# Start-up phase reworked: input and projection-weight loads on the sync queue, on-chip weight casts, regrouped value matmuls and a shorter layer-norm root refinement

A Trainium2 kernel in raw Bass for eight cores, reviewed for correctness before it was run.

## The reference

~~~python
import numpy as np
import jax
import jax.numpy as jnp
def _softmax(x, axis=-1):
    return jax.nn.softmax(x, axis=axis)
def _gelu(x):
    return jax.nn.gelu(x, approximate=True)
def _silu(x):
    return jax.nn.silu(x)
def _sigmoid(x):
    return jax.nn.sigmoid(x)
def _layernorm(x, axis=-1, eps=1e-5):
    m = jnp.mean(x, axis=axis, keepdims=True)
    v = jnp.var(x, axis=axis, keepdims=True)
    return (x - m) / jnp.sqrt(v + eps)
def _scatter_add(tgt, idx, src, axis=0):
    return tgt.at[idx].add(src)
def _segment_sum(src, seg, n):
    return jax.ops.segment_sum(src, seg, n)
kernel_name = 'mk_prb_d1_jaxref_1024_ac2e21'
def setup_inputs(seed: int = 0):
    np.random.seed(seed)
    _w = jnp.asarray
    def _L0_attn_setup():
        import math
        import jax, jax.numpy as jnp
        import numpy as np
        NUM_HEADS = 8
        ATTN_STD = np.array([1.0, 2.0, 4.0, 8.0, 1.0, 2.0, 4.0, 8.0], dtype=np.float32)
        ATTN_OFFSET = np.array([-1.0, -2.0, -4.0, -8.0, -1.0, -2.0, -4.0, -8.0], dtype=np.float32)
        def _gaussian_attn_weights(qlen, dtype):
            stds = jnp.asarray(ATTN_STD, dtype=dtype)[:, None, None]
            offs = jnp.asarray(ATTN_OFFSET, dtype=dtype)[:, None, None]
            q = jnp.arange(qlen, dtype=dtype)[None, :, None]
            k = jnp.arange(qlen, dtype=dtype)[None, None, :]
            dist = k - q - offs
            inv_norm = 1.0 / (stds * math.sqrt(2.0 * math.pi))
            return inv_norm * jnp.exp(-0.5 * (dist / stds) ** 2)
        key = jax.random.key(seed)
        k1, k2, k3 = jax.random.split(key, 3)
        B, L, D = (2, 2048, 1024)
        values = jax.random.normal(k1, (B, L, D), dtype=jnp.float32)
        input_weights = 0.02 * jax.random.normal(k2, (D, D), dtype=jnp.float32)
        output_weight = 0.02 * jax.random.normal(k3, (D, D), dtype=jnp.float32)
        return {'values': values, 'input_weights': input_weights, 'output_weight': output_weight}
    _L0_attn_in = _L0_attn_setup()
    def _L0_ffn_setup():
        import jax, jax.numpy as jnp
        import numpy as np
        B, S, D = (4, 2048, 1024)
        N_EXPERTS, EXPERT_SIZE = (16, 256)
        WIDTH = N_EXPERTS * EXPERT_SIZE
        key = jax.random.key(seed)
        k_x, k_w1, k_w2, k_g = jax.random.split(key, 4)
        x = jax.random.normal(k_x, (B, S, D), dtype=jnp.float32)
        w1 = jax.random.normal(k_w1, (D, WIDTH), dtype=jnp.float32) / np.sqrt(D).astype(np.float32)
        b1 = jnp.zeros((WIDTH,), dtype=jnp.float32)
        w2 = jax.random.normal(k_w2, (WIDTH, D), dtype=jnp.float32) / np.sqrt(WIDTH).astype(np.float32)
        b2 = jnp.zeros((D,), dtype=jnp.float32)
        return {'x': x, 'w1': w1, 'b1': b1, 'w2': w2, 'b2': b2}
    _L0_ffn_in = _L0_ffn_setup()
    _d = {
        "L0_attn_values": _L0_attn_in["values"],
        "L0_attn_input_weights": _L0_attn_in["input_weights"],
        "L0_attn_output_weight": _L0_attn_in["output_weight"],
        "L0_ffn_w1": _L0_ffn_in["w1"],
        "L0_ffn_b1": _L0_ffn_in["b1"],
        "L0_ffn_w2": _L0_ffn_in["w2"],
        "L0_ffn_b2": _L0_ffn_in["b2"],
    }
    _x0 = _d["L0_attn_values"]
    _d["L0_attn_values"] = jax.random.normal(jax.random.fold_in(jax.random.key(seed), 1), (4, 4096, 1024), dtype=_x0.dtype)
    del _x0
    return _d
def reference(L0_attn_values, L0_attn_input_weights, L0_attn_output_weight, L0_ffn_w1, L0_ffn_b1, L0_ffn_w2, L0_ffn_b2):
    def _L0_attn_ref(values, input_weights, output_weight):
        import math
        import jax, jax.numpy as jnp
        import numpy as np
        NUM_HEADS = 8
        ATTN_STD = np.array([1.0, 2.0, 4.0, 8.0, 1.0, 2.0, 4.0, 8.0], dtype=np.float32)
        ATTN_OFFSET = np.array([-1.0, -2.0, -4.0, -8.0, -1.0, -2.0, -4.0, -8.0], dtype=np.float32)
        def _gaussian_attn_weights(qlen, dtype):
            stds = jnp.asarray(ATTN_STD, dtype=dtype)[:, None, None]
            offs = jnp.asarray(ATTN_OFFSET, dtype=dtype)[:, None, None]
            q = jnp.arange(qlen, dtype=dtype)[None, :, None]
            k = jnp.arange(qlen, dtype=dtype)[None, None, :]
            dist = k - q - offs
            inv_norm = 1.0 / (stds * math.sqrt(2.0 * math.pi))
            return inv_norm * jnp.exp(-0.5 * (dist / stds) ** 2)
        B, L, D = values.shape
        H = NUM_HEADS
        pd = D // H
        v = values @ input_weights.T
        v = v.reshape(B, L, H, pd).transpose(0, 2, 1, 3)
        probs = _gaussian_attn_weights(L, values.dtype)
        attended = jnp.einsum('hqk,bhkd->bhqd', probs, v)
        attended = attended.transpose(0, 2, 1, 3).reshape(B, L, D)
        return attended @ output_weight.T
    def _L0_ffn_ref(x, w1, b1, w2, b2):
        import jax, jax.numpy as jnp
        import numpy as np
        B, S, D = (4, 2048, 1024)
        N_EXPERTS, EXPERT_SIZE = (16, 256)
        WIDTH = N_EXPERTS * EXPERT_SIZE
        h = jax.nn.relu(jnp.einsum('bsd,dw->bsw', x, w1) + b1)
        return jnp.einsum('bsw,wd->bsd', h, w2) + b2
    x = L0_attn_values
    xn = _layernorm(x, axis=-1)
    x = x + _L0_attn_ref(xn, L0_attn_input_weights, L0_attn_output_weight) + _L0_ffn_ref(xn, L0_ffn_w1, L0_ffn_b1, L0_ffn_w2, L0_ffn_b2)
    return x
~~~

## The kernel before

This version passed the check below.

~~~python
import math
import numpy as np
import concourse.bass as bass
import concourse.mybir as mybir
from concourse.bass_utils import run_bass_kernel_spmd
F32 = mybir.dt.float32
BF16 = mybir.dt.bfloat16
AF = mybir.ActivationFunctionType
ALU = mybir.AluOpType
B, S, D, WID, NH = 4, 4096, 1024, 4096, 8
EPS = 1e-5
OWN = 2048
NT = 17
TOK = NT * 128
NO = 16
STD = [1.0, 2.0, 4.0, 8.0]
OFF = [-1.0, -2.0, -4.0, -8.0]
REACH = [16, 30, 62, 124]
PCOL = [128 + 2 * r for r in REACH]
POFF = [sum(PCOL[:k]) for k in range(4)]
GW = PCOL[3]
BASE = 16512
ACC_AT = 0
XN_AT = ACC_AT + 16 * 4096
WIN_AT = XN_AT + 8 * TOK * 2
V_AT = WIN_AT + 16384
ATT_AT = V_AT + NT * 2048
WOUT_AT = ATT_AT + 32768
MISC_AT = WOUT_AT + 16384
NPIECE = 4
PW = WID // NPIECE
PB = PW // 128
VORDER = [(0, 0, 256), (1, 0, 256), (0, 256, 256), (1, 256, 256), (2, 0, 256), (2, 256, 256),
          (0, 512, 256), (1, 512, 256), (2, 512, 256), (3, 0, 256), (3, 256, 256), (3, 512, 256),
          (0, 768, 256), (1, 768, 256), (2, 768, 256), (3, 768, 256)]
XT = 9
NP = 5
NSLOT = 6
VORDER += [(t, gq * 512, 512) for t in range(4, NT) for gq in range(2)]
NF2 = 32 * NPIECE + 1
def out_group(g2):
    if g2 >= NF2 - 2:
        return NO - 1, 512 + 256 * (g2 - (NF2 - 2)), 256
    o, gq = divmod(g2 % 32, 2)
    return o, gq * 512, 512
ROOT_BEHIND = {16: 7, 17: 8, 19: 9, 20: 10, 21: 11, 22: 12, 23: 13, 25: 14, 26: 15, 27: 16}
def groups_of(t):
    return max(i for i, g in enumerate(VORDER) if g[0] <= t) + 1
def build_nc():
    nc = bass.Bass("TRN2", target_bir_lowering=False)
    xp = nc.dram_tensor("xp", [TOK, D], F32, kind="ExternalInput").ap()
    w1 = nc.dram_tensor("w1", [D, WID], F32, kind="ExternalInput").ap()
    w2 = nc.dram_tensor("w2", [WID, D], F32, kind="ExternalInput").ap()
    wint = nc.dram_tensor("wint", [4, 2, 128, 1024], F32, kind="ExternalInput").ap()
    woutt = nc.dram_tensor("woutt", [D, D], F32, kind="ExternalInput").ap()
    small = nc.dram_tensor("small", [128, 36], F32, kind="ExternalInput").ap()
    b2t = nc.dram_tensor("b2t", [128, D], F32, kind="ExternalInput").ap()
    out = nc.dram_tensor("out", [OWN, D], F32, kind="ExternalOutput").ap()
    def at(name, cols, dt, off):
        return nc.alloc_sbuf_tensor_at(name, [128, cols], dt, offset=BASE + off).ap()
    acc = [at(f"acc{i}", 1024, F32, ACC_AT + i * 4096) for i in range(NO)]
    xn = at("xn", 8 * TOK, BF16, XN_AT)
    win_sb = at("win_sb", 8192, BF16, WIN_AT)
    vt = at("vt", NT * 1024, BF16, V_AT)
    att = at("att", 8 * OWN, BF16, ATT_AT)
    wout_sb = at("wout_sb", 8192, BF16, WOUT_AT)
    xntm = [at(f"xntm{i}", 1024, BF16, ATT_AT + (0, 2048, 4096, 6144, 28672, 30720)[i]) for i in range(NSLOT)]
    g0 = at("g0", GW, F32, ATT_AT + 8192)
    psq = [at(f"psq{k}", PCOL[k], F32, ATT_AT + 12288 + k * 1536) for k in range(4)]
    xh = at("xh", 1024, F32, ATT_AT + 24576)
    w1p = [at(f"w1p{i}", 8 * PW, BF16, (WIN_AT, V_AT + 16384)[i]) for i in range(2)]
    w2p = [at(f"w2p{i}", PB * 1024, BF16, (V_AT, ATT_AT + 16384)[i]) for i in range(2)]
    hid = [at(f"hid{i}", PB * 512, BF16, ATT_AT + i * 8192) for i in range(2)]
    b2_sb = at("b2_sb", 1024, F32, MISC_AT)
    prob = at("prob", sum(PCOL), BF16, MISC_AT + 4096)
    id_sb = at("id_sb", 128, BF16, MISC_AT + 6144)
    small_sb = at("small_sb", 36, F32, MISC_AT + 6400)
    one_sb = at("one_sb", 1, F32, MISC_AT + 7680)
    eps_sb = at("eps_sb", 1, F32, MISC_AT + 7744)
    lninv = at("lninv", 4, F32, MISC_AT + 7776)
    pre_sb = at("pre_sb", 1, F32, MISC_AT + 7712)
    st6 = [at(f"st6{i}", 12, F32, MISC_AT + 6592 + i * 64) for i in range(2)]
    mv = at("mv", 2 * NT, F32, MISC_AT + 6720)
    ve = at("ve", NT, F32, MISC_AT + 6880)
    rs = at("rs", NT, F32, MISC_AT + 6976)
    nw = at("nw", NT, F32, MISC_AT + 7072)
    i0 = at("i0", 128, F32, MISC_AT + 7168)
    def xin(t):
        return acc[t] if t < NO else xh
    pb = [nc.alloc_psum_tensor(f"pb{i}", [128, 512], F32).ap() for i in range(8)]
    ptr = [pb[6 + i].bitcast(BF16) for i in range(2)]
    sem = nc.alloc_semaphore
    s_x = [sem(f"s_x{i}") for i in range(NT)]
    s_i0, s_id, s_one, s_small, s_b2 = sem("s_i0"), sem("s_id"), sem("s_one"), sem("s_small"), sem("s_b2")
    s_win = [sem(f"s_win{i}") for i in range(4)]
    s_wout = sem("s_wout")
    s_w1 = [sem(f"s_w1{i}") for i in range(2)]
    s_w2 = [sem(f"s_w2{i}") for i in range(2)]
    s_iota, s_prob, s_step = sem("s_iota"), sem("s_prob"), sem("s_step")
    s_var, s_r0, s_root, s_xn = sem("s_var"), sem("s_r0"), sem("s_root"), sem("s_xn")
    s_xt, s_xfm = sem("s_xt"), sem("s_xfm")
    s_xd = [sem(f"s_xd{t}") for t in range(XT, NT)]
    s_vmm, s_vev = sem("s_vmm"), sem("s_vev")
    s_amm, s_ata, s_atd = sem("s_amm"), sem("s_ata"), sem("s_atd")
    s_omm, s_xb, s_y = sem("s_omm"), sem("s_xb"), sem("s_y")
    s_f1, s_relu, s_f2, s_fin = sem("s_f1"), sem("s_relu"), sem("s_f2"), sem("s_fin")
    s_o = sem("s_o")
    with nc.Block() as block:
        @block.sync
        def _(sync):
            sync.dma_start(xin(0)[:, :], xp[0:128, :]).then_inc(s_x[0], 16)
            sync.wait_ge(s_x[6], 16)
            sync.dma_start(small_sb[:, :], small[:, :]).then_inc(s_small, 16)
            sync.wait_ge(s_x[NT - 1], 16)
            for t in range(XT, NT):
                sync.wait_ge(s_xn, t + 1)
                sync.dma_start_transpose(
                    xn.rearrange("p (c n) -> p c n", c=8)[:, :, t * 128:(t + 1) * 128],
                    xntm[t % NSLOT][:, :]).then_inc(s_xd[t - XT], 16)
            sync.wait_ge(s_wout, 16)
            sync.dma_start(b2_sb[:, :], b2t[:, :]).then_inc(s_b2, 16)
            for g2 in range(32 * (NPIECE - 1), NF2):
                o, col, n = out_group(g2)
                sync.wait_ge(s_fin, g2 + 1)
                sync.dma_start(out[o * 128:(o + 1) * 128, col:col + n],
                               acc[o][:, col:col + n]).then_inc(s_o, 16)
            sync.wait_ge(s_o, 16 * (NF2 - 32 * (NPIECE - 1)))
            sync.nop()
        @block.gpsimd
        def _(g):
            def load_x(t):
                g.dma_start(xin(t)[:, :], xp[t * 128:(t + 1) * 128, :]).then_inc(s_x[t], 16)
            def load_win(q):
                g.dma_start(win_sb.rearrange("p (q h n) -> p q h n", q=4, h=2)[:, q, :, :],
                            wint[q].rearrange("h p n -> p h n")).then_inc(s_win[q], 16)
            load_x(1)
            load_win(0)
            g.iota(i0[:, :], pattern=[[-1, 128]], base=0, channel_multiplier=1,
                   allow_small_or_imprecise_dtypes=True).then_inc(s_i0, 1)
            load_x(2)
            load_win(1)
            load_x(3)
            load_win(2)
            load_x(4)
            load_win(3)
            for t in range(5, NT):
                load_x(t)
            g.iota(g0[:, :], pattern=[[-1, GW]], base=REACH[3], channel_multiplier=1,
                   allow_small_or_imprecise_dtypes=True).then_inc(s_iota, 1)
            def root(t):
                r, q, ve1 = rs[:, t:t + 1], nw[:, t:t + 1], ve[:, t:t + 1]
                g.wait_ge(s_r0, t + 1)
                done = 4 * (t - NP)
                g.tensor_scalar(ve1, mv[:, 2 * t + 1:2 * t + 2], float(np.float32(EPS)), None,
                                op0=ALU.add).then_inc(s_step, 1)
                g.tensor_tensor(q, r, r, op=ALU.mult).then_inc(s_step, 1)
                g.wait_ge(s_step, done + 2)
                g.tensor_tensor(q, q, ve1, op=ALU.mult).then_inc(s_step, 1)
                g.wait_ge(s_step, done + 3)
                g.tensor_scalar(q, q, -0.5, 1.5, op0=ALU.mult, op1=ALU.add).then_inc(s_step, 1)
                g.wait_ge(s_step, done + 4)
                g.tensor_tensor(r, r, q, op=ALU.mult).then_inc(s_root, 1)
            for t in range(NP, NT):
                root(t)
            g.wait_ge(s_xd[NT - 1 - XT], 16)
            g.dma_start(wout_sb.rearrange("p (c n) -> p c n", c=8),
                        woutt.rearrange("(c p) n -> p c n", p=128)).then_inc(s_wout, 16)
            def load_w1(p):
                g.dma_start(
                    w1p[p % 2].rearrange("p (c n) -> p c n", c=8),
                    w1.rearrange("(c p) n -> p c n", p=128)[:, :, p * PW:(p + 1) * PW]
                ).then_inc(s_w1[p % 2], 16)
            def load_w2(p):
                g.dma_start(
                    w2p[p % 2].rearrange("p (c n) -> p c n", c=PB),
                    w2.rearrange("(c p) n -> p c n", p=128)[:, p * PB:(p + 1) * PB, :]
                ).then_inc(s_w2[p % 2], 16)
            g.wait_ge(s_amm, 24)
            load_w1(0)
            g.wait_ge(s_amm, 32)
            load_w2(0)
            g.wait_ge(s_b2, 16)
            for o in range(NO):
                g.wait_ge(s_y, 2 * (o + 1))
                g.tensor_tensor(acc[o][:, :], acc[o][:, :], b2_sb[:, :], op=ALU.add).then_inc(s_xb, 1)
            g.wait_ge(s_omm, 32)
            load_w1(1)
            load_w2(1)
            for p in range(2, NPIECE):
                g.wait_ge(s_f1, 4 * PB * (p - 1))
                load_w1(p)
                g.wait_ge(s_f2, 32 * (p - 1))
                load_w2(p)
        @block.tensor
        def _(pe):
            def transposes(t):
                pe.wait_ge(s_xn, t + 1)
                if t >= 2:
                    pe.wait_ge(s_xfm, t - 1)
                for dc in range(8):
                    mm = pe.transpose(ptr[t % 2][:, dc * 128:(dc + 1) * 128],
                                      xntm[t % NSLOT][:, dc * 128:(dc + 1) * 128], id_sb[:, :])
                mm.then_inc(s_xt, 1)
            def values(i):
                t, col, n = VORDER[i]
                q, nq = col // 256, n // 256
                if t < XT:
                    pe.wait_ge(s_xfm, t + 1)
                else:
                    pe.wait_ge(s_xd[t - XT], 16)
                if t == 0:
                    pe.wait_ge(s_win[q], 16)
                if i >= 4:
                    pe.wait_ge(s_vev, i - 3)
                for dc in range(8):
                    mm = pe.matmul(
                        pb[i % 4][:, 0:n],
                        xn[:, dc * TOK + t * 128:dc * TOK + (t + 1) * 128],
                        win_sb.rearrange("p (q c n) -> p q c n", q=4, c=8)[:, q:q + nq, dc, :],
                        start=(dc == 0), stop=(dc == 7))
                mm.then_inc(s_vmm, 1)
            def attend(c):
                pe.wait_ge(s_vev, groups_of(4 * c + 4))
                if c == 0:
                    pe.wait_ge(s_prob, 4)
                for h in range(NH):
                    a = 8 * c + h
                    k, r = h % 4, REACH[h % 4]
                    if a >= 4:
                        pe.wait_ge(s_ata if a % 2 == 0 else s_atd, a // 2 - 1)
                    tiles = [t for t in range(4 * c - 1, 4 * c + 5) if t >= 0]
                    for t in tiles:
                        left = 128 * t - r
                        lo, hi = max(512 * c, left), min(512 * c + 512, left + PCOL[k])
                        mm = pe.matmul(
                            pb[4 + a % 4][:, lo - 512 * c:hi - 512 * c],
                            vt[:, t * 1024 + h * 128:t * 1024 + (h + 1) * 128],
                            prob[:, POFF[k] + lo - left:POFF[k] + hi - left],
                            start=(t == tiles[0]), stop=(t == tiles[-1]), skip_group_check=True)
                    mm.then_inc(s_amm, 1)
            def project(c):
                pe.wait_ge(s_ata, 4 * (c + 1))
                pe.wait_ge(s_atd, 4 * (c + 1))
                if c == 0:
                    pe.wait_ge(s_wout, 16)
                    pe.wait_ge(s_vev, len(VORDER))
                for og in range(8 * c, 8 * c + 8):
                    o, gq = divmod(og, 2)
                    if og >= 4:
                        pe.wait_ge(s_y, og - 3)
                    for h in range(NH):
                        mm = pe.matmul(
                            pb[og % 4][:, :],
                            att[:, h * OWN + o * 128:h * OWN + (o + 1) * 128],
                            wout_sb[:, h * 1024 + gq * 512:h * 1024 + (gq + 1) * 512],
                            start=(h == 0), stop=(h == 7))
                    mm.then_inc(s_omm, 1)
            def widen(p, c):
                for b in range(PB):
                    g1 = (4 * p + c) * PB + b
                    if g1 == 0:
                        pe.wait_ge(s_ata, 16)
                        pe.wait_ge(s_atd, 16)
                    if g1 >= 4:
                        pe.wait_ge(s_relu, g1 - 3)
                    if c == 0 and b == 0:
                        pe.wait_ge(s_w1[p % 2], 16 * (p // 2 + 1))
                    for dc in range(8):
                        col = dc * PW + b * 128
                        mm = pe.matmul(
                            pb[4 + g1 % 4][:, :], w1p[p % 2][:, col:col + 128],
                            xn[:, dc * TOK + c * 512:dc * TOK + (c + 1) * 512],
                            start=(dc == 0), stop=(dc == 7))
                    mm.then_inc(s_f1, 1)
            def narrow(p, c):
                i = 4 * p + c
                pe.wait_ge(s_relu, PB * (i + 1))
                if c == 0:
                    pe.wait_ge(s_w2[p % 2], 16 * (p // 2 + 1))
                for g2 in range(8 * i, NF2 if i == 4 * NPIECE - 1 else 8 * i + 8):
                    o, col, n = out_group(g2)
                    tt = o % 4
                    if g2 == 0:
                        pe.wait_ge(s_y, 32)
                    if g2 >= 4:
                        pe.wait_ge(s_fin, g2 - 3)
                    for b in range(PB):
                        mm = pe.matmul(
                            pb[g2 % 4][:, 0:n],
                            hid[i % 2][:, b * 512 + tt * 128:b * 512 + (tt + 1) * 128],
                            w2p[p % 2][:, b * 1024 + col:b * 1024 + col + n],
                            start=(b == 0), stop=(b == PB - 1))
                    mm.then_inc(s_f2, 1)
            def warm(n):
                for _ in range(n):
                    pe.matmul(pb[5][:, 0:128], id_sb[:, :], id_sb[:, :], start=True, stop=True)
            pe.wait_ge(s_id, 1)
            warm(44)
            transposes(0)
            warm(36)
            values(0)
            transposes(1)
            warm(14)
            values(1)
            warm(14)
            values(2)
            transposes(2)
            for i in range(3, 7):
                values(i)
            transposes(3)
            for i in range(7, 12):
                values(i)
            transposes(4)
            for i in range(12, 16):
                values(i)
            for t in range(4, NT):
                values(2 * t + 8)
                if t + 1 < XT:
                    transposes(t + 1)
                values(2 * t + 9)
            attend(0)
            attend(1)
            attend(2)
            project(0)
            attend(3)
            project(1)
            project(2)
            project(3)
            widen(0, 0)
            for i in range(4 * NPIECE):
                if i + 1 < 4 * NPIECE:
                    widen(*divmod(i + 1, 4))
                narrow(*divmod(i, 4))
        @block.vector
        def _(v):
            def stats(t):
                v.wait_ge(s_x[t], 16)
                v.bn_stats(st6[t % 2][:, 0:6], xin(t)[:, 0:512])
                v.bn_stats(st6[t % 2][:, 6:12], xin(t)[:, 512:1024])
                v.drain()
                if t >= NP:
                    v.bn_aggr(mv[:, 2 * t:2 * t + 2], st6[t % 2][:, :]).then_inc(s_var, 1)
                    return
                v.bn_aggr(mv[:, 2 * t:2 * t + 2], st6[t % 2][:, :])
                v.drain()
                v.tensor_scalar(ve[:, t:t + 1], mv[:, 2 * t + 1:2 * t + 2], float(np.float32(EPS)),
                                None, op0=ALU.add).then_inc(s_var, 1)
            def normalise(t):
                r, q = rs[:, t:t + 1], nw[:, t:t + 1]
                if t >= NP:
                    v.wait_ge(s_root, t - NP + 1)
                else:
                    v.wait_ge(s_r0, t + 1)
                    v.scalar_tensor_tensor(q, r, ve[:, t:t + 1], r, op0=ALU.mult, op1=ALU.mult)
                    v.drain()
                    v.tensor_scalar(q, q, -0.5, 1.5, op0=ALU.mult, op1=ALU.add)
                    v.drain()
                    v.tensor_mul(r, r, q)
                    v.drain()
                if NSLOT <= t < XT + NSLOT:
                    v.wait_ge(s_xt, t - NSLOT + 1)
                elif t >= XT + NSLOT:
                    v.wait_ge(s_xd[t - NSLOT - XT], 16)
                v.tensor_scalar(xntm[t % NSLOT][:, :], xin(t)[:, :], mv[:, 2 * t:2 * t + 1], r,
                                op0=ALU.subtract, op1=ALU.mult).then_inc(s_xn, 1)
            def att_odd(c):
                for a in range(8 * c + 1, 8 * c + 8, 2):
                    v.wait_ge(s_amm, a + 1)
                    col = (a % 8) * OWN + c * 512
                    v.tensor_copy(att[:, col:col + 512], pb[4 + a % 4][:, :]).then_inc(s_atd, 1)
            def residual(c):
                for og in range(8 * c, 8 * c + 8):
                    o, gq = divmod(og, 2)
                    dst = acc[o][:, gq * 512:(gq + 1) * 512]
                    v.wait_ge(s_omm, og + 1)
                    v.tensor_tensor(dst, pb[og % 4][:, :], dst, op=ALU.add).then_inc(s_y, 1)
            v.memset(eps_sb[:, :], float(np.float32(EPS)))
            for k in range(4):
                v.memset(lninv[:, k:k + 1], -math.log(STD[k] * math.sqrt(2.0 * math.pi)))
            v.memset(one_sb[:, :], 1.0).then_inc(s_one, 1)
            v.wait_ge(s_i0, 1)
            v.tensor_scalar(id_sb[:, :], i0[:, :], 0.0, None, op0=ALU.is_equal).then_inc(s_id, 1)
            for t in range(5):
                stats(t)
                normalise(t)
            stats(5)
            for t in range(5, NT):
                if t + 1 < NT:
                    stats(t + 1)
                normalise(t)
            att_odd(0)
            att_odd(1)
            att_odd(2)
            residual(0)
            att_odd(3)
            residual(1)
            residual(2)
            residual(3)
            for g2 in range(NF2):
                o, col, n = out_group(g2)
                dst = acc[o][:, col:col + n]
                if g2 < 32 and col == 0:
                    v.wait_ge(s_xb, o + 1)
                v.wait_ge(s_f2, g2 + 1)
                v.tensor_tensor(dst, pb[g2 % 4][:, 0:n], dst, op=ALU.add).then_inc(s_fin, 1)
        @block.scalar
        def _(sc):
            def rstd(t):
                r = rs[:, t:t + 1]
                sc.wait_ge(s_var, t + 1)
                if t >= NP:
                    sc.activation(r, mv[:, 2 * t + 1:2 * t + 2], AF.Ln, bias=eps_sb[:, 0:1])
                else:
                    sc.activation(r, ve[:, t:t + 1], AF.Ln)
                sc.drain()
                sc.activation(r, r, AF.Exp, scale=-0.5).then_inc(s_r0, 1)
            def xn_out(t):
                sc.wait_ge(s_xt, t + 1)
                sc.copy(xn.rearrange("p (c n) -> p c n", c=8)[:, :, t * 128:(t + 1) * 128],
                        ptr[t % 2][:, :].rearrange("p (c n) -> p c n", c=8)).then_inc(s_xfm, 1)
            def value_out(i):
                t, col, n = VORDER[i]
                sc.wait_ge(s_vmm, i + 1)
                sc.copy(vt[:, t * 1024 + col:t * 1024 + col + n], pb[i % 4][:, 0:n]).then_inc(s_vev, 1)
            def kernel_row(k):
                lo = REACH[3] - REACH[k]
                if k == 0:
                    sc.wait_ge(s_iota, 1)
                    sc.wait_ge(s_small, 16)
                sc.activation(psq[k][:, :], g0[:, lo:lo + PCOL[k]], AF.Square,
                              bias=one_sb[:, 0:1], scale=small_sb[:, 32 + k:33 + k])
                sc.drain()
                sc.activation(prob[:, POFF[k]:POFF[k] + PCOL[k]], psq[k][:, :], AF.Exp,
                              bias=lninv[:, k:k + 1], scale=-0.5).then_inc(s_prob, 1)
            def att_even(c):
                for a in range(8 * c, 8 * c + 8, 2):
                    sc.wait_ge(s_amm, a + 1)
                    col = (a % 8) * OWN + c * 512
                    sc.copy(att[:, col:col + 512], pb[4 + a % 4][:, :]).then_inc(s_ata, 1)
            sc.wait_ge(s_one, 1)
            sc.activation(pre_sb[:, :], one_sb[:, :], AF.Ln)
            rstd(0)
            xn_out(0)
            rstd(1)
            value_out(0)
            xn_out(1)
            rstd(2)
            value_out(1)
            value_out(2)
            xn_out(2)
            value_out(3)
            rstd(3)
            for i in range(4, 7):
                value_out(i)
            xn_out(3)
            value_out(7)
            rstd(4)
            for i in range(8, 12):
                value_out(i)
            xn_out(4)
            rstd(5)
            value_out(12)
            value_out(13)
            rstd(6)
            value_out(14)
            value_out(15)
            for t in range(4, NT):
                value_out(2 * t + 8)
                if t + 1 < XT:
                    xn_out(t + 1)
                if 2 * t + 8 in ROOT_BEHIND:
                    rstd(ROOT_BEHIND[2 * t + 8])
                value_out(2 * t + 9)
                if 2 * t + 9 in ROOT_BEHIND:
                    rstd(ROOT_BEHIND[2 * t + 9])
                if 10 <= t < 14:
                    kernel_row(t - 10)
            for c in range(4):
                att_even(c)
            sc.wait_ge(s_small, 16)
            for g1 in range(4 * NPIECE * PB):
                i, b = divmod(g1, PB)
                blk = (i // 4) * PB + b
                sc.wait_ge(s_f1, g1 + 1)
                sc.activation(hid[i % 2][:, b * 512:(b + 1) * 512], pb[4 + g1 % 4][:, :], AF.Relu,
                              bias=small_sb[:, blk:blk + 1]).then_inc(s_relu, 1)
    return nc
_NC_CACHE = None
def kernel(L0_attn_values, L0_attn_input_weights, L0_attn_output_weight,
           L0_ffn_w1, L0_ffn_b1, L0_ffn_w2, L0_ffn_b2):
    global _NC_CACHE
    x = np.asarray(L0_attn_values, dtype=np.float32)
    wint = np.asarray(L0_attn_input_weights, dtype=np.float32).T.reshape(2, 4, 128, 4, 256)
    wint = np.ascontiguousarray(wint.transpose(3, 0, 2, 1, 4)).reshape(4, 2, 128, 1024)
    woutt = np.ascontiguousarray(np.asarray(L0_attn_output_weight, dtype=np.float32).T)
    w1 = np.ascontiguousarray(np.asarray(L0_ffn_w1, dtype=np.float32))
    w2 = np.ascontiguousarray(np.asarray(L0_ffn_w2, dtype=np.float32))
    b1 = np.asarray(L0_ffn_b1, dtype=np.float32)
    b2 = np.asarray(L0_ffn_b2, dtype=np.float32)
    b2t = np.ascontiguousarray(np.broadcast_to(b2[None, :], (128, D)))
    if _NC_CACHE is None:
        _NC_CACHE = build_nc()
    nc = _NC_CACHE
    in_maps = []
    for c in range(8):
        b = c // 2
        if c % 2 == 0:
            xp = np.ascontiguousarray(x[b, :TOK])
            sgn = 1.0
        else:
            xp = np.ascontiguousarray(x[b, S - TOK:][::-1])
            sgn = -1.0
        small = np.empty((128, 36), dtype=np.float32)
        small[:, :32] = b1.reshape(32, 128).T
        small[:, 32:] = [sgn / std for std in STD]
        in_maps.append(dict(xp=xp, w1=w1, w2=w2, wint=wint, woutt=woutt,
                            small=small, b2t=b2t))
    res = run_bass_kernel_spmd(nc, in_maps, core_ids=list(range(8)))
    outp = np.empty((B, S, D), dtype=np.float32)
    for c in range(8):
        b = c // 2
        o = res.results[c]["out"]
        if c % 2 == 0:
            outp[b, :OWN] = o
        else:
            outp[b, OWN:] = o[::-1]
    return outp
~~~

## The change

The change moves the activation and input-weight loads from the software DMA queue to the sync engine's hardware queue. The fp32 weights land in staging tiles `wst`, laid over memory that is idle early on, and ScalarE and VectorE each cast half of every quarter to bf16. The first four value tiles use fewer, wider matmul groups, and the per-engine schedules are reordered to match. The Newton step for the reciprocal root is folded into three `tensor_scalar` operations, so ScalarE can start its logarithm straight from the variance.

~~~diff
--- before.py
+++ after.py
@@ -29,11 +29,12 @@
 MISC_AT = WOUT_AT + 16384
 NPIECE = 4
 PW = WID // NPIECE
 PB = PW // 128
-VORDER = [(0, 0, 256), (1, 0, 256), (0, 256, 256), (1, 256, 256), (2, 0, 256), (2, 256, 256),
-          (0, 512, 256), (1, 512, 256), (2, 512, 256), (3, 0, 256), (3, 256, 256), (3, 512, 256),
-          (0, 768, 256), (1, 768, 256), (2, 768, 256), (3, 768, 256)]
+VORDER = [(0, 0, 256), (1, 0, 256), (0, 256, 256), (1, 256, 256), (2, 0, 512),
+          (0, 512, 256), (1, 512, 256), (2, 512, 256), (3, 0, 512),
+          (0, 768, 256), (1, 768, 256), (2, 768, 256), (3, 512, 512)]
+NV4 = len(VORDER)
 XT = 9
 NP = 5
 NSLOT = 6
 VORDER += [(t, gq * 512, 512) for t in range(4, NT) for gq in range(2)]
@@ -42,9 +43,9 @@
     if g2 >= NF2 - 2:
         return NO - 1, 512 + 256 * (g2 - (NF2 - 2)), 256
     o, gq = divmod(g2 % 32, 2)
     return o, gq * 512, 512
-ROOT_BEHIND = {16: 7, 17: 8, 19: 9, 20: 10, 21: 11, 22: 12, 23: 13, 25: 14, 26: 15, 27: 16}
+ROOT_BEHIND = {13: 7, 14: 8, 16: 9, 17: 10, 18: 11, 19: 12, 20: 13, 22: 14, 23: 15, 24: 16}
 def groups_of(t):
     return max(i for i, g in enumerate(VORDER) if g[0] <= t) + 1
 def build_nc():
     nc = bass.Bass("TRN2", target_bir_lowering=False)
@@ -67,8 +68,9 @@
     xntm = [at(f"xntm{i}", 1024, BF16, ATT_AT + (0, 2048, 4096, 6144, 28672, 30720)[i]) for i in range(NSLOT)]
     g0 = at("g0", GW, F32, ATT_AT + 8192)
     psq = [at(f"psq{k}", PCOL[k], F32, ATT_AT + 12288 + k * 1536) for k in range(4)]
     xh = at("xh", 1024, F32, ATT_AT + 24576)
+    wst = [at(f"wst{q}", 2048, F32, (WOUT_AT, WOUT_AT + 8192, V_AT + 18432, V_AT + 26624)[q]) for q in range(4)]
     w1p = [at(f"w1p{i}", 8 * PW, BF16, (WIN_AT, V_AT + 16384)[i]) for i in range(2)]
     w2p = [at(f"w2p{i}", PB * 1024, BF16, (V_AT, ATT_AT + 16384)[i]) for i in range(2)]
     hid = [at(f"hid{i}", PB * 512, BF16, ATT_AT + i * 8192) for i in range(2)]
     b2_sb = at("b2_sb", 1024, F32, MISC_AT)
@@ -92,8 +94,9 @@
     sem = nc.alloc_semaphore
     s_x = [sem(f"s_x{i}") for i in range(NT)]
     s_i0, s_id, s_one, s_small, s_b2 = sem("s_i0"), sem("s_id"), sem("s_one"), sem("s_small"), sem("s_b2")
     s_win = [sem(f"s_win{i}") for i in range(4)]
+    s_wa, s_wd = sem("s_wa"), sem("s_wd")
     s_wout = sem("s_wout")
     s_w1 = [sem(f"s_w1{i}") for i in range(2)]
     s_w2 = [sem(f"s_w2{i}") for i in range(2)]
     s_iota, s_prob, s_step = sem("s_iota"), sem("s_prob"), sem("s_step")
@@ -107,10 +110,24 @@
     s_o = sem("s_o")
     with nc.Block() as block:
         @block.sync
         def _(sync):
-            sync.dma_start(xin(0)[:, :], xp[0:128, :]).then_inc(s_x[0], 16)
-            sync.wait_ge(s_x[6], 16)
+            def load_x(t):
+                sync.dma_start(xin(t)[:, :], xp[t * 128:(t + 1) * 128, :]).then_inc(s_x[t], 16)
+            def load_win(q):
+                sync.dma_start(wst[q].rearrange("p (h n) -> p h n", h=2),
+                               wint[q].rearrange("h p n -> p h n")).then_inc(s_win[q], 16)
+            load_x(0)
+            load_x(1)
+            load_win(0)
+            load_x(2)
+            load_win(1)
+            load_x(3)
+            load_win(2)
+            load_x(4)
+            load_win(3)
+            for t in range(5, NT):
+                load_x(t)
             sync.dma_start(small_sb[:, :], small[:, :]).then_inc(s_small, 16)
             sync.wait_ge(s_x[NT - 1], 16)
             for t in range(XT, NT):
                 sync.wait_ge(s_xn, t + 1)
@@ -127,40 +144,22 @@
             sync.wait_ge(s_o, 16 * (NF2 - 32 * (NPIECE - 1)))
             sync.nop()
         @block.gpsimd
         def _(g):
-            def load_x(t):
-                g.dma_start(xin(t)[:, :], xp[t * 128:(t + 1) * 128, :]).then_inc(s_x[t], 16)
-            def load_win(q):
-                g.dma_start(win_sb.rearrange("p (q h n) -> p q h n", q=4, h=2)[:, q, :, :],
-                            wint[q].rearrange("h p n -> p h n")).then_inc(s_win[q], 16)
-            load_x(1)
-            load_win(0)
             g.iota(i0[:, :], pattern=[[-1, 128]], base=0, channel_multiplier=1,
                    allow_small_or_imprecise_dtypes=True).then_inc(s_i0, 1)
-            load_x(2)
-            load_win(1)
-            load_x(3)
-            load_win(2)
-            load_x(4)
-            load_win(3)
-            for t in range(5, NT):
-                load_x(t)
             g.iota(g0[:, :], pattern=[[-1, GW]], base=REACH[3], channel_multiplier=1,
                    allow_small_or_imprecise_dtypes=True).then_inc(s_iota, 1)
             def root(t):
                 r, q, ve1 = rs[:, t:t + 1], nw[:, t:t + 1], ve[:, t:t + 1]
+                done = 2 * (t - NP)
                 g.wait_ge(s_r0, t + 1)
-                done = 4 * (t - NP)
-                g.tensor_scalar(ve1, mv[:, 2 * t + 1:2 * t + 2], float(np.float32(EPS)), None,
-                                op0=ALU.add).then_inc(s_step, 1)
-                g.tensor_tensor(q, r, r, op=ALU.mult).then_inc(s_step, 1)
+                g.tensor_scalar(ve1, mv[:, 2 * t + 1:2 * t + 2], float(np.float32(EPS)), -0.5,
+                                op0=ALU.add, op1=ALU.mult).then_inc(s_step, 1)
+                g.wait_ge(s_step, done + 1)
+                g.tensor_scalar(q, ve1, r, r, op0=ALU.mult, op1=ALU.mult).then_inc(s_step, 1)
                 g.wait_ge(s_step, done + 2)
-                g.tensor_tensor(q, q, ve1, op=ALU.mult).then_inc(s_step, 1)
-                g.wait_ge(s_step, done + 3)
-                g.tensor_scalar(q, q, -0.5, 1.5, op0=ALU.mult, op1=ALU.add).then_inc(s_step, 1)
-                g.wait_ge(s_step, done + 4)
-                g.tensor_tensor(r, r, q, op=ALU.mult).then_inc(s_root, 1)
+                g.tensor_scalar(r, q, 1.5, r, op0=ALU.add, op1=ALU.mult).then_inc(s_root, 1)
             for t in range(NP, NT):
                 root(t)
             g.wait_ge(s_xd[NT - 1 - XT], 16)
             g.dma_start(wout_sb.rearrange("p (c n) -> p c n", c=8),
@@ -208,9 +207,10 @@
                     pe.wait_ge(s_xfm, t + 1)
                 else:
                     pe.wait_ge(s_xd[t - XT], 16)
                 if t == 0:
-                    pe.wait_ge(s_win[q], 16)
+                    pe.wait_ge(s_wa, q + 1)
+                    pe.wait_ge(s_wd, q + 1)
                 if i >= 4:
                     pe.wait_ge(s_vev, i - 3)
                 for dc in range(8):
                     mm = pe.matmul(
@@ -294,31 +294,29 @@
             def warm(n):
                 for _ in range(n):
                     pe.matmul(pb[5][:, 0:128], id_sb[:, :], id_sb[:, :], start=True, stop=True)
             pe.wait_ge(s_id, 1)
-            warm(44)
+            warm(56)
             transposes(0)
-            warm(36)
+            warm(24)
+            transposes(1)
             values(0)
-            transposes(1)
-            warm(14)
+            warm(8)
             values(1)
-            warm(14)
-            values(2)
             transposes(2)
-            for i in range(3, 7):
+            for i in range(2, 5):
                 values(i)
             transposes(3)
-            for i in range(7, 12):
+            for i in range(5, 9):
                 values(i)
             transposes(4)
-            for i in range(12, 16):
+            for i in range(9, NV4):
                 values(i)
             for t in range(4, NT):
-                values(2 * t + 8)
+                values(NV4 + 2 * (t - 4))
                 if t + 1 < XT:
                     transposes(t + 1)
-                values(2 * t + 9)
+                values(NV4 + 2 * (t - 4) + 1)
             attend(0)
             attend(1)
             attend(2)
             project(0)
@@ -337,33 +335,32 @@
                 v.wait_ge(s_x[t], 16)
                 v.bn_stats(st6[t % 2][:, 0:6], xin(t)[:, 0:512])
                 v.bn_stats(st6[t % 2][:, 6:12], xin(t)[:, 512:1024])
                 v.drain()
-                if t >= NP:
-                    v.bn_aggr(mv[:, 2 * t:2 * t + 2], st6[t % 2][:, :]).then_inc(s_var, 1)
-                    return
-                v.bn_aggr(mv[:, 2 * t:2 * t + 2], st6[t % 2][:, :])
-                v.drain()
-                v.tensor_scalar(ve[:, t:t + 1], mv[:, 2 * t + 1:2 * t + 2], float(np.float32(EPS)),
-                                None, op0=ALU.add).then_inc(s_var, 1)
+                v.bn_aggr(mv[:, 2 * t:2 * t + 2], st6[t % 2][:, :]).then_inc(s_var, 1)
             def normalise(t):
                 r, q = rs[:, t:t + 1], nw[:, t:t + 1]
                 if t >= NP:
                     v.wait_ge(s_root, t - NP + 1)
                 else:
+                    v.tensor_scalar(ve[:, t:t + 1], mv[:, 2 * t + 1:2 * t + 2], float(np.float32(EPS)), -0.5,
+                                    op0=ALU.add, op1=ALU.mult)
+                    v.drain()
                     v.wait_ge(s_r0, t + 1)
-                    v.scalar_tensor_tensor(q, r, ve[:, t:t + 1], r, op0=ALU.mult, op1=ALU.mult)
+                    v.tensor_scalar(q, ve[:, t:t + 1], r, r, op0=ALU.mult, op1=ALU.mult)
                     v.drain()
-                    v.tensor_scalar(q, q, -0.5, 1.5, op0=ALU.mult, op1=ALU.add)
-                    v.drain()
-                    v.tensor_mul(r, r, q)
+                    v.tensor_scalar(r, q, 1.5, r, op0=ALU.add, op1=ALU.mult)
                     v.drain()
                 if NSLOT <= t < XT + NSLOT:
                     v.wait_ge(s_xt, t - NSLOT + 1)
                 elif t >= XT + NSLOT:
                     v.wait_ge(s_xd[t - NSLOT - XT], 16)
                 v.tensor_scalar(xntm[t % NSLOT][:, :], xin(t)[:, :], mv[:, 2 * t:2 * t + 1], r,
                                 op0=ALU.subtract, op1=ALU.mult).then_inc(s_xn, 1)
+            def cast_win(q):
+                v.wait_ge(s_win[q], 16)
+                v.tensor_copy(win_sb.rearrange("p (q h n) -> p q h n", q=4, h=2)[:, q, 1, :],
+                              wst[q][:, 1024:2048]).then_inc(s_wd, 1)
             def att_odd(c):
                 for a in range(8 * c + 1, 8 * c + 8, 2):
                     v.wait_ge(s_amm, a + 1)
                     col = (a % 8) * OWN + c * 512
@@ -379,11 +376,17 @@
                 v.memset(lninv[:, k:k + 1], -math.log(STD[k] * math.sqrt(2.0 * math.pi)))
             v.memset(one_sb[:, :], 1.0).then_inc(s_one, 1)
             v.wait_ge(s_i0, 1)
             v.tensor_scalar(id_sb[:, :], i0[:, :], 0.0, None, op0=ALU.is_equal).then_inc(s_id, 1)
-            for t in range(5):
+            stats(0)
+            stats(1)
+            normalise(0)
+            cast_win(0)
+            normalise(1)
+            for t in range(2, 5):
                 stats(t)
                 normalise(t)
+                cast_win(t - 1)
             stats(5)
             for t in range(5, NT):
                 if t + 1 < NT:
                     stats(t + 1)
@@ -407,18 +410,19 @@
         def _(sc):
             def rstd(t):
                 r = rs[:, t:t + 1]
                 sc.wait_ge(s_var, t + 1)
-                if t >= NP:
-                    sc.activation(r, mv[:, 2 * t + 1:2 * t + 2], AF.Ln, bias=eps_sb[:, 0:1])
-                else:
-                    sc.activation(r, ve[:, t:t + 1], AF.Ln)
+                sc.activation(r, mv[:, 2 * t + 1:2 * t + 2], AF.Ln, bias=eps_sb[:, 0:1])
                 sc.drain()
                 sc.activation(r, r, AF.Exp, scale=-0.5).then_inc(s_r0, 1)
             def xn_out(t):
                 sc.wait_ge(s_xt, t + 1)
                 sc.copy(xn.rearrange("p (c n) -> p c n", c=8)[:, :, t * 128:(t + 1) * 128],
                         ptr[t % 2][:, :].rearrange("p (c n) -> p c n", c=8)).then_inc(s_xfm, 1)
+            def cast_win(q):
+                sc.wait_ge(s_win[q], 16)
+                sc.copy(win_sb.rearrange("p (q h n) -> p q h n", q=4, h=2)[:, q, 0, :],
+                        wst[q][:, 0:1024]).then_inc(s_wa, 1)
             def value_out(i):
                 t, col, n = VORDER[i]
                 sc.wait_ge(s_vmm, i + 1)
                 sc.copy(vt[:, t * 1024 + col:t * 1024 + col + n], pb[i % 4][:, 0:n]).then_inc(s_vev, 1)
@@ -439,41 +443,46 @@
                     sc.copy(att[:, col:col + 512], pb[4 + a % 4][:, :]).then_inc(s_ata, 1)
             sc.wait_ge(s_one, 1)
             sc.activation(pre_sb[:, :], one_sb[:, :], AF.Ln)
             rstd(0)
+            rstd(1)
+            cast_win(0)
             xn_out(0)
-            rstd(1)
-            value_out(0)
             xn_out(1)
             rstd(2)
+            value_out(0)
             value_out(1)
+            cast_win(1)
+            xn_out(2)
             value_out(2)
-            xn_out(2)
+            rstd(3)
             value_out(3)
-            rstd(3)
-            for i in range(4, 7):
-                value_out(i)
+            cast_win(2)
+            value_out(4)
             xn_out(3)
+            value_out(5)
+            rstd(4)
+            value_out(6)
+            cast_win(3)
             value_out(7)
-            rstd(4)
-            for i in range(8, 12):
-                value_out(i)
+            value_out(8)
             xn_out(4)
             rstd(5)
+            value_out(9)
+            value_out(10)
+            rstd(6)
+            value_out(11)
             value_out(12)
-            value_out(13)
-            rstd(6)
-            value_out(14)
-            value_out(15)
             for t in range(4, NT):
-                value_out(2 * t + 8)
+                i = NV4 + 2 * (t - 4)
+                value_out(i)
                 if t + 1 < XT:
                     xn_out(t + 1)
-                if 2 * t + 8 in ROOT_BEHIND:
-                    rstd(ROOT_BEHIND[2 * t + 8])
-                value_out(2 * t + 9)
-                if 2 * t + 9 in ROOT_BEHIND:
-                    rstd(ROOT_BEHIND[2 * t + 9])
+                if i in ROOT_BEHIND:
+                    rstd(ROOT_BEHIND[i])
+                value_out(i + 1)
+                if i + 1 in ROOT_BEHIND:
+                    rstd(ROOT_BEHIND[i + 1])
                 if 10 <= t < 14:
                     kernel_row(t - 10)
             for c in range(4):
                 att_even(c)
~~~

## The check

The check is the build for the chip, then a run in the instruction-level simulator with its race detector on. The run must end, and the outputs must be finite and agree with the reference within bounds. The ways it can end:

A. it passes
B. a data race: two accesses to the same memory (SBUF, PSUM or DRAM) that nothing orders, a PSUM bank conflict among them
C. a semaphore race: a wait that different increments can meet, or an increment or clear that is not ordered with a wait and can change what the wait sees
D. deadlock or hang: instructions wait on each other for ever, whether the build finds the cycle, the simulator stops, or the run times out
E. NaN or inf turns up in an output or on the way
F. wrong values: finite, but they differ from the reference by more than the check allows
G. a read of memory that was never written or still holds another tile's data, or an access out of bounds
H. the build refuses the kernel: no space, an operand or instruction that the hardware rules do not allow, or a check of the builder such as low-precision accumulation
I. the chip stops the program with an error

## The review, before the run

**Same-engine ordering on VectorE (highest risk).** The old `stats(t)` for `t < NP` ran `bn_aggr` into `mv`, then `v.drain()`, then the `tensor_scalar` that reads `mv[:, 2 * t + 1:2 * t + 2]`. The new `stats` ends at `v.bn_aggr(mv[:, 2 * t:2 * t + 2], ...).then_inc(s_var, 1)`. The read now opens `normalise(t)`: `v.tensor_scalar(ve[:, t:t + 1], mv[:, 2 * t + 1:2 * t + 2], ..., -0.5, ...)`. The nearest drain and `v.wait_ge(s_r0, t + 1)` both come after that read.

Per tile:
- t=0: `stats(1)` runs in between and contains a drain, so the read is ordered.
- t=1: `normalise(0)` runs in between and contains drains, so the read is ordered.
- t=2, 3, 4: the loop calls `stats(t)` and then `normalise(t)`. `bn_aggr` writes columns 2t and 2t+1, and the very next Vector instruction reads column 2t+1. No drain and no wait separates them.
- t>=5: the read of `mv` follows `s_root`, which descends from `s_var` through ScalarE and GpSimd, so it is ordered.

The Trainium skill's VectorE page says program order does not make a same-engine read-after-write safe, with stale reads measured. The `s_var` increment does not help, because VectorE never waits on it here. Every other dependent pair on VectorE and ScalarE has a drain or a semaphore chain: `bn_stats` to `bn_aggr`, Ln to Exp, Square to Exp, and the three refinement steps. A race detector should report this pair at t=2.

**Staging tiles.**
- `wst[0]` and `wst[1]` lie under `wout_sb`. The `wout` load waits on `s_xd[7]`, which follows `normalise(16)` and so every Vector cast. GpSimd has also waited for `s_r0 >= 17`, which follows every ScalarE cast. Safe.
- `wst[2]` and `wst[3]` start at `V_AT + 18432`, which is `vt` tile 9, and end exactly at `ATT_AT`. A `vt` write for t>=9 follows `s_vmm`, and PE has by then waited for `s_wa` and `s_wd` to reach 4. Safe.
- `w1p[0]` overwrites `win_sb` only after `s_amm >= 24`, later than all value matmuls. Safe.

**Weight layout and DMA.** Staging is fp32 to fp32, so the hardware queue performs no cast. `wint[q]` is (h, p, 4·256) and `win_sb` is (q, 8, 256). Half h therefore covers 1024 columns, matching both casts.

**VORDER.** There are 13 early groups, covering each of tiles 0–3 over columns 0–1023 exactly once. The wide group (2,0,512) is index 4, after tile 0 waited for q=1 at index 2. (3,512,512) is index 12, after q=3 at index 9. A group of 512 fp32 columns fills one bank. The `ROOT_BEHIND` keys all shift by three, matching 16 to 13.

**Semaphore counts.** `s_wa` and `s_wd` each receive four ordered increments, with waits of 1 to 4. `s_step` gains two per root, `done = 2 * (t - NP)`, with waits of +1 and +2. `s_var` and `s_r0` remain 17 in tile order. Each activation and input-weight load keeps its own semaphore.

**Deadlock.** `rstd(1)` needs `stats(1)`, now ahead of `normalise(0)`. `xn_out(1)` needs `transposes(1)`, now ahead of `values(0)`. `values(2)` needs both `cast_win(1)` calls, which depend only on earlier work. `xn_out(2)` needs `transposes(2)`, issued before `values(2)`. The same trace closes through `value_out(12)`.

**PSUM.** Value banks 0–3 are guarded by `s_vev >= i - 3`, and transpose banks 6 and 7 by `s_xfm`. Warm matmuls use bank 5. Safe.

**Numerics.** q = -0.5(var+eps)r², then r(q+1.5), is the same Newton step. `eps_sb` is written before `s_one`. Safe.

Least trusted place: the undrained read of `mv` at the top of `normalise` for t = 2, 3, 4.

A 17, B 74, C 1, D 2, E 1, F 1, G 2, H 2, I 0.

Forecast: B.

## The result

The version failed with a data race.

~~~text
RaceCondition: Single-core race (core 0)
READ(mv_96) without proper synchronization with prior op WRITE(mv_96) which is DVE instruction #25, but this READ is only synchronized with DVE instructions through #24.
Prior Instruction I-3797 : DVE BNStatsAggregate out=[dt.float32@mv_96_set+4:[[34, 128], [1, 2]]] in=[dt.float32@st60_94_set:[[12, 128], [1, 12]]]  update:S[s_var]++1
Current Instruction I-3798 : DVE TensorScalarPtr out=[dt.float32@ve_97_set+2:[[17, 128], [1, 1]]] in=[dt.float32@mv_96_set+5:[[34, 128], [1, 1]], 0.000009999999747378752, -0.5] op0=AluOpType.add reverse0=False op1=AluOpType.mult reverse1=False apply_transpose=False is_tensor_scalar_addr=False is_scalar_tensor_tensor=False is_tensor_tensor_scan=False negate_second_output=False 
~~~

## The repair

A later version passed the same check. Against the failing version:

~~~diff
--- before.py
+++ after.py
@@ -342,6 +342,7 @@
                 if t >= NP:
                     v.wait_ge(s_root, t - NP + 1)
                 else:
+                    v.drain()
                     v.tensor_scalar(ve[:, t:t + 1], mv[:, 2 * t + 1:2 * t + 2], float(np.float32(EPS)), -0.5,
                                     op0=ALU.add, op1=ALU.mult)
                     v.drain()
~~~

## Why

**The fault.** For `t < NP`, the old `stats(t)` ran `v.bn_aggr(...)`, then `v.drain()`, then the `tensor_scalar` that read `mv[:, 2 * t + 1:2 * t + 2]` into `ve`. The change ends `stats` at `v.bn_aggr(mv[:, 2 * t:2 * t + 2], st6[t % 2][:, :]).then_inc(s_var, 1)`. It moves the `tensor_scalar` to the top of the `else` branch of `normalise`. The drain that stood between the two was not carried along: the drains in the new `normalise` come after that read, and the one left in `stats` comes before `bn_aggr`.

The `s_var` increment does not order the pair. Only ScalarE waits on it, in `rstd`. VectorE's `v.wait_ge(s_r0, t + 1)` would order the read indirectly, but it comes after the read.

**Why tile 2 is the first to fail.** The schedule calls `stats(0)`, `stats(1)`, `normalise(0)`, `cast_win(0)`, `normalise(1)`, then a loop from t=2 that calls `stats(t)`, `normalise(t)` and `cast_win(t - 1)`. For t=0 the drain inside `stats(1)` lies between write and read. For t=1 the drains inside `normalise(0)` do. For t=2 the read directly follows the write.

**The message agrees by count.** Count the Vector instructions without the drains:
- six memsets (1–6) and the identity build (7);
- `stats(0)` is 8–10 and `stats(1)` is 11–13;
- `normalise(0)` is 14–17, `cast_win(0)` is 18, `normalise(1)` is 19–22;
- `stats(2)` is 23, 24 and 25.

Number 25 is therefore the `bn_aggr` of tile 2. The last drain before the read stands after number 24, which gives "only synchronized with DVE instructions through #24". The offsets agree too: the write is at `mv_96_set+4`, which is 2·2. The read is at `mv_96_set+5`, and its output is at `ve_97_set+2`.

**The repair.** It adds one line, `v.drain()`, before the moved `tensor_scalar` in the `else` branch. At t=2, 3 and 4 the drain now stands between `bn_aggr` and the read, so the write is finished before the read starts. This is a cure: it restores the order that the earlier passing version had. For t=0 and t=1 the line is redundant, since those reads were already ordered. Nothing else differs between the failing and the passing version.

The staging tiles, the halved casts, the new `VORDER` and the three-instruction root step stayed as they were, and that version passed. The staging tiles, the halved casts and the new `VORDER` are not part of this fault.

**What the evidence does not settle.** The message reports one race, at t=2. Tiles 3 and 4 have the same sequence of calls, but the failing run does not show a report for them. Another possible repair moves `v.wait_ge(s_r0, t + 1)` above the `tensor_scalar`. `s_r0` reaches t + 1 only after `rstd(t)` has waited for `s_var`, so that would order the pair without an added drain. That is not run.

## On a chip

It can probably do harm: the Trainium skill's VectorE page reports stale reads measured on trn2 when one Vector instruction reads what the one just before it wrote with no semaphore between them. Here a stale variance would spoil the refinement factor, and so the normalised rows of the tile. The measured cases used other instruction pairs, and this pair was not run on a chip.

## The review in hindsight

The review was right in cause, letter and place. The deciding step was to compare old and new `stats` and follow the read that had moved: "The nearest drain and `v.wait_ge(s_r0, t + 1)` both come after that read." It then went through the call order tile by tile instead of judging `normalise` alone. That cleared t=0 and t=1 and left t=2, 3 and 4. The tool stopped at t=2, the first of these.

It also noted that the `s_var` increment gives no protection because "VectorE never waits on it here". Its finding that every other dependent pair was ordered is consistent with the repaired version, which passed with one added drain. No flaw in the review affects the forecast.

## What to carry to other kernels

When an instruction moves from one helper to another, check whether the drain or wait in front of it moved too. A semaphore increment on the producer orders nothing for an engine that, before the read, waits neither on it nor on a later semaphore that depends on it, even when producer and reader share that engine. Expand the call order for each trip: interleaved calls can supply a drain by accident in the first trips and leave the later ones bare.
